# A change to a kernel

A Trainium2 kernel in raw Bass. Each change is traced through the code before it is run; then its result is given, and at the end why.

## The inputs

From the reference program:

~~~python
kernel_name = 'mk_seq_preln_d1_jaxref_r8_c82277'
_drawn_inputs = setup_inputs
def setup_inputs(seed: int=0):
    np.random.seed(seed)
    _w = jnp.asarray
    def _L0_attn_setup():
        import jax, jax.numpy as jnp
        import numpy as np
        D_ATT_IN = 128
        NUM_HEADS = 16
        D_Q = 64
        D_V = 64
        D_MODEL = 128
        def _trunc_normal(key, shape, std):
            return jax.random.truncated_normal(key, -3.0, 3.0, shape, dtype=jnp.float32) * std
        key = jax.random.key(seed)
        k_x, k_q, k_k, k_v, k_o = jax.random.split(key, 5)
        def init_w(k, out_f, in_f):
            s = np.sqrt(2.0 / (in_f + out_f))
            return _trunc_normal(k, (out_f, in_f), s)
        return {'in_features': jax.random.normal(k_x, (4, 256, D_ATT_IN), dtype=jnp.float32), 'w_q': init_w(k_q, NUM_HEADS * D_Q, D_ATT_IN), 'w_k': init_w(k_k, NUM_HEADS * D_Q, D_ATT_IN), 'w_v': init_w(k_v, NUM_HEADS * D_V, D_ATT_IN), 'w_o': init_w(k_o, D_MODEL, NUM_HEADS * D_V)}
    _L0_attn_in = _L0_attn_setup()
    def _L0_ffn_setup():
        import jax, jax.numpy as jnp
        import numpy as np
        E, K, D, H = (8, 2, 128, 256)
        B, S = (1, 128)
        def _grouped_swiglu(x_sorted, counts, w1, w2, w3):
            if hasattr(jax.lax, 'ragged_dot'):
                gs = counts.astype(jnp.int32)
                h = jax.nn.silu(jax.lax.ragged_dot(x_sorted, w1, gs)) * jax.lax.ragged_dot(x_sorted, w3, gs)
                return jax.lax.ragged_dot(h, w2, gs)
            pos = jnp.arange(x_sorted.shape[0])
            eid = jnp.searchsorted(jnp.cumsum(counts), pos, side='right')
            out = jnp.zeros((x_sorted.shape[0], w2.shape[-1]), x_sorted.dtype)
            for e in range(w1.shape[0]):
                xm = jnp.where((eid == e)[:, None], x_sorted, 0.0)
                he = jax.nn.silu(xm @ w1[e]) * (xm @ w3[e])
                out = out + he @ w2[e]
            return out
        key = jax.random.key(seed)
        k0, k1, k2, k3, k4 = jax.random.split(key, 5)
        sD = 1.0 / np.sqrt(D)
        sH = 1.0 / np.sqrt(H)
        return {'hidden_states': jax.random.normal(k0, (B, S, D), jnp.float32), 'gate_w': jax.random.normal(k1, (E, D), jnp.float32) * sD, 'w1': jax.random.normal(k2, (E, D, H), jnp.float32) * sD, 'w2': jax.random.normal(k3, (E, H, D), jnp.float32) * sH, 'w3': jax.random.normal(k4, (E, D, H), jnp.float32) * sD}
    _L0_ffn_in = _L0_ffn_setup()
    _d = {'L0_attn_in_features': _L0_attn_in['in_features'], 'L0_attn_w_q': _L0_attn_in['w_q'], 'L0_attn_w_k': _L0_attn_in['w_k'], 'L0_attn_w_v': _L0_attn_in['w_v'], 'L0_attn_w_o': _L0_attn_in['w_o'], 'L0_ffn_gate_w': _L0_ffn_in['gate_w'], 'L0_ffn_w1': _L0_ffn_in['w1'], 'L0_ffn_w2': _L0_ffn_in['w2'], 'L0_ffn_w3': _L0_ffn_in['w3']}
    _x0 = _d['L0_attn_in_features']
    _d['L0_attn_in_features'] = jax.random.normal(jax.random.fold_in(jax.random.key(seed), 1), (4, 1024, 128), dtype=_x0.dtype)
    del _x0
    return _d
def setup_inputs(seed=0):
    import zlib
    import numpy as np
    out = dict(_drawn_inputs(seed))
    spreads = {}
    factors = {}
    for name, (base, spread) in spreads.items():
        noise = np.random.default_rng([zlib.crc32(name.encode()), seed]).standard_normal(out[name].shape)
        drawn = base * np.exp(spread * noise) if base else spread * noise
        out[name] = jnp.asarray(drawn.astype(out[name].dtype))
    for name, factor in factors.items():
        out[name] = (out[name] * factor).astype(out[name].dtype)
    return out
~~~

## The kernel

This version passes the check below. Parts that the changes do not touch are left out, as marked.

~~~python
from contextlib import ExitStack
import numpy as np
import concourse.bass as bass
from concourse import mybir
P = 128
B, S, D = 4, 1024, 128
E, H, K = 8, 256, 2
F_ATT = 1024
EPS = 1e-5
N_TOK = B * S
QT = S // P
PAIR = 2
NU = PAIR * QT
N_TILES = B * QT
FC = F_ATT // P
GROUPS = [(a, 4) for a in range(0, N_TILES - 4, 4)] + [(N_TILES - 4, 2), (N_TILES - 2, 2)]
NG = len(GROUPS)
ROWS_RING = 16
GROUPS_OF = {a + n: gr for gr, (a, n) in enumerate(GROUPS) for n in range(GROUPS[gr][1])}
ROW = D + 4
COL_DEST, COL_W = D, D + 1
STRETCH = N_TOK + P
LANES = 8
MOST_TILES = (K * N_TOK + E * (P - 1)) // P
NT = -(-MOST_TILES // LANES) * LANES
SPARE = NT - K * N_TOK // P
XS_ROWS = E * STRETCH + SPARE * P
YB_ROWS = K * N_TOK + (E + SPARE) * P
MASK = -3.0e38
LIST0 = 4
XT_LEAD, TV_LEAD, S_LEAD = 3, 2, 1
STAT1_LEAD, NORM1_LEAD, STAT1_GROUP = 9, 4, 4
PV_LAG, X1_LAG, NORM2_LAG, X2T_LAG, L_LAG, TOP_LAG = 1, 2, 3, 4, 5, 6
ROUTE_LAG, RANK_LAG, PLACE_LAG = 6, 7, 8
def build(nc, x, w_q, w_k, w_v, w_o, gate_w, w1, w2, w3, out):
    f32, bf16 = mybir.dt.float32, mybir.dt.bfloat16
    i32, u32 = mybir.dt.int32, mybir.dt.uint32
    ALU, ACT, AX = mybir.AluOpType, mybir.ActivationFunctionType, mybir.AxisListType
    ds = bass.ds
    xs = nc.dram_tensor("expert_rows", (XS_ROWS, ROW), f32, kind="Internal").ap()
    yb = nc.dram_tensor("choice_rows", (YB_ROWS, D), f32, kind="Internal").ap()
    ctx = ExitStack()
    with ctx:
        def sb(name, shape, dt=f32):
            return ctx.enter_context(nc.sbuf_tensor(name, shape, dt))
        def pb(name):
            return ctx.enter_context(nc.psum_tensor(name, [P, 512], f32))
        def sem(name):
            return ctx.enter_context(nc.semaphore(name))
        X = sb("X", [P, N_TILES, D])
        WB = sb("WB", [P, E, 2 * H])
        wq_sb, wk_sb, wo_sb, wv_sb = (WB[:, 2 * n:2 * n + 2, :].rearrange("p a b -> p (a b)") for n in range(4))
        wq_sb, wk_sb, wv_sb = (w.rearrange("p (c d) -> p c d", c=FC) for w in (wq_sb, wk_sb, wv_sb))
        woT = sb("woT", [P, FC, P])
        A_sb, M_sb = sb("A_sb", [P, P]), sb("M_sb", [P, P])
        gw_sb, gwT = sb("gw_sb", [E, D]), sb("gwT", [P, E])
        w2_sb = sb("w2_sb", [P, E, H // P, D])
        identf, identb = sb("identf", [P, P]), sb("identb", [P, P], bf16)
        maskb = sb("maskb", [P, P], bf16)
        before = sb("before", [P, P], bf16)
        onesb = sb("onesb", [P, P], bf16)
        halves = sb("halves", [P, STAT1_GROUP])
        iota8 = sb("iota8", [P, E])
        stretch0 = sb("stretch0", [P, E])
        dests = sb("dests", [P, B // PAIR, PAIR, QT, K])
        xn = sb("xn", [P, 4, D])
        XX = sb("XX", [P, N_TILES + 4, P])
        TL = sb("TL", [P, N_TILES + L_LAG + TV_LEAD, 2 * P + E])
        Pr = sb("Pr", [P, 2, S])
        PT = sb("PT", [P, 2, S])
# ... lines 71 to 79 left out
        hot = sb("hot", [P, N_TILES, K, E], bf16)
        chosen = sb("chosen", [P, N_TILES, E], bf16)
        newc, seen = sb("newc", [P, NG, E], bf16), sb("seen", [P, NG + 1, E], bf16)
        place = sb("place", [P, N_TILES, E])
        picked = sb("picked", [P, 2, 4, K, E])
        slots = sb("slots", [P, N_TILES, K], u32)
        cnt, cnti = sb("cnt", [1, E]), sb("cnti", [1, E], i32)
        nti, ntf, zero8, ntcum = sb("nti", [1, E], i32), sb("ntf", [1, E]), sb("zero8", [1, E]), sb("ntcum", [1, E])
        pad0 = sb("pad0", [1, E], i32)
        iotat = sb("iotat", [1, NT])
        past, pastn = sb("past", [1, NT, E]), sb("pastn", [1, NT, E])
        e_of, s_of, i_of, r_of = (sb(n, [1, NT]) for n in ("e_of", "s_of", "i_of", "r_of"))
        row0, eidx = sb("row0", [1, NT], i32), sb("eidx", [1, LIST0 + NT], i32)
        padrows = sb("padrows", [P, E + SPARE, ROW])
        xt = sb("xt", [P, LANES, ROW])
        xTs = sb("xTs", [P, 2, P])
        sil, g = sb("sil", [P, 2, H]), sb("g", [P, 2, H])
        gTs = sb("gTs", [P, 2, H])
        ysb, ydest = sb("ysb", [P, LANES, D]), sb("ydest", [P, LANES], u32)
        FIN = 4
        NF = N_TILES // FIN
        ZF = 4
        yf = XX[:, 0:ZF * K * FIN, :].rearrange("p (z k i) d -> p z k i d", z=ZF, k=K)
        pS = [ctx.enter_context(nc.psum_tensor(f"scores{i}", [P, 1024], f32)) for i in range(2)]
        pT, (pM, pO) = [pb("turned0"), pb("turned1")], [pb("mixed"), pb("weighed")]
        bank = [pS[0][:, 0:512], pS[0][:, 512:], pS[1][:, 0:512], pS[1][:, 512:], *pT, pM, pO]
        x_head, x_mid, x_tail = sem("x_head"), sem("x_mid"), sem("x_tail")
        wqk_in, wv_in, wo_in, gw_in, w_in = sem("wqk_in"), sem("wv_in"), sem("wo_in"), sem("gw_in"), sem("w_in")
        const0, ident_rdy, consts, pads_rdy = sem("const0"), sem("ident_rdy"), sem("consts"), sem("pads_rdy")
        A_mm, woT_mm, M_mm, gwT_mm = sem("A_mm"), sem("woT_mm"), sem("M_mm"), sem("gwT_mm")
        A_rdy, woT_rdy, M_rdy, gwT_rdy = sem("A_rdy"), sem("woT_rdy"), sem("M_rdy"), sem("gwT_rdy")
# ... lines 111 to 123 left out
        y_out = [sem(f"y_out{j}") for j in range(LANES)]
        xT_mm, xT_rdy, h_mm, sil_rdy, g_rdy = sem("xT_mm"), sem("xT_rdy"), sem("h_mm"), sem("sil_rdy"), sem("g_rdy")
        gT_mm, gT_rdy, y_mm, y_rdy = sem("gT_mm"), sem("gT_rdy"), sem("y_mm"), sem("y_rdy")
        yf_in = [sem(f"yf_in{j}") for j in range(ZF)]
        sum0, sum1, out_done = sem("sum0"), sem("sum1"), sem("out_done")
        N_CONST, N_PADS, M_TILES = 6 + K, 8, NT // LANES
        def is_tile(u):
            return 0 <= u < N_TILES
        def blocks(u):
            return u % NU // PAIR + 1
        def keys_of(u):
            return u // NU * NU + u % PAIR, u
        def chunks(u):
            return sum(-(-blocks(v) // 4) for v in range(u))
        def token_tile(u):
            return u // NU * NU + (u % PAIR) * QT + u % NU // PAIR
        def group_at(s, lag):
            return next((gr for gr, (a, n) in enumerate(GROUPS) if a + n - 1 + lag == s), None)
        def wait(eng, semaphore, count):
            if count > 0:
                eng.wait_ge(semaphore, count)
        def has_xx(s):
            return is_tile(s + XT_LEAD) or is_tile(s - X2T_LAG)
        def has_tl(s):
            return is_tile(s + TV_LEAD) or is_tile(s - L_LAG)
        def n_xx(s):
            return sum(has_xx(z) for z in range(-XT_LEAD, s + 1))
        def n_tl(s):
            return sum(has_tl(z) for z in range(-TV_LEAD, s + 1))
        LAST_SLOT = N_TILES - 1 + PLACE_LAG
        block = ctx.enter_context(nc.Block())
        def pad(eng, experts):
            eng.wait_ge(pads_rdy, N_PADS)
            eng.wait_ge(list_rdy, 1)
            _, starts = nc.values_load_multi_w_load_instructions(
                pad0[0:1, experts[0]:experts[-1] + 1], engines=[eng.engine], min_val=0, max_val=XS_ROWS - P)
            for e, r in zip(experts, starts):
                eng.dma_start(xs[ds(r, P), :], padrows[:, e, :]).then_inc(padded, 16)
        @block.sync
        def _(sp):
            xv = x.rearrange("b (i p) d -> p b i d", p=P)
            Xv = X[:, :, :].rearrange("p (b i) d -> p b i d", b=B)
            for b in range(PAIR):
                sp.dma_start(Xv[:, b, 0:2, :], xv[:, b, 0:2, :]).then_inc(x_head, 16)
            sp.dma_start(wq_sb, w_q.rearrange("(p c) i -> p c i", p=P)).then_inc(wqk_in, 16)
            sp.dma_start(wk_sb, w_k.rearrange("(p c) i -> p c i", p=P)).then_inc(wqk_in, 16)
            sp.dma_start(wo_sb, w_o).then_inc(wo_in, 16)
            sp.dma_start(wv_sb, w_v.rearrange("(p c) i -> p c i", p=P)).then_inc(wv_in, 16)
            sp.dma_start(gw_sb[:, :], gate_w).then_inc(gw_in, 16)
            for b in range(PAIR):
                sp.dma_start(Xv[:, b, 2:QT, :], xv[:, b, 2:QT, :]).then_inc(x_mid, 16)
            for b in range(PAIR, B):
                sp.dma_start(Xv[:, b, :, :], xv[:, b, :, :]).then_inc(x_tail, 16)
            sp.dma_start(w2_sb[:, :, :, :].rearrange("p e t d -> p (e t) d"),
                         w2.rearrange("e (t p) d -> p (e t) d", p=P)).then_inc(w_in, 16)
            sp.wait_ge(A_mm, 1)
            sp.wait_ge(M_mm, 1)
            sp.dma_start(WB[:, :, 0:H], w1.rearrange("e p h -> p e h")).then_inc(w_in, 16)
            sp.dma_start(WB[:, :, H:2 * H], w3.rearrange("e p h -> p e h")).then_inc(w_in, 16)
            sp.wait_ge(pads_rdy, N_PADS)
            sp.dma_start(xs[E * STRETCH:XS_ROWS, :].rearrange("(j p) c -> p j c", p=P),
                         padrows[:, E:, :]).then_inc(padded, 16)
            pad(sp, range(E // 2))
            for gr in range(NG):
                sp.wait_ge(scattered[gr], 16 * K * GROUPS[gr][1])
            sp.wait_ge(padded, 16 * (E + 1))
            sp.wait_ge(list_rdy, 2)
            def load(m):
                _, firsts = nc.values_load_multi_w_load_instructions(
                    row0[0:1, ds(m * LANES, LANES)], engines=[sp.engine], min_val=0, max_val=XS_ROWS - P)
                for j, r in enumerate(firsts):
                    if not isinstance(m, int):
                        sp.wait_ge(y_rdy, m * LANES + j - LANES + 1)
                    sp.dma_start(xt[:, j, :], xs[ds(r, P), :]).then_inc(xt_in[j], 16)
            load(0)
            with sp.Fori(1, M_TILES) as m:
                load(m)
            for j in range(LANES):
                sp.wait_ge(y_out[j], 16 * M_TILES)
            yv = yb[0:K * N_TOK, :].rearrange("(k c i p) d -> p k c i d", k=K, c=NF, i=FIN)
            ov = out.rearrange("b (c i p) d -> (b c) p i d", c=NF // B, i=FIN)
            def fetch(c):
                for k in range(K):
                    sp.dma_start(yf[:, c % ZF, k, :, :], yv[:, k, c, :, :]).then_inc(yf_in[c % ZF], 16)
            for c in range(ZF):
                fetch(c)
            for c in range(NF):
                sp.wait_ge(sum1, c + 1)
                sp.dma_start(ov[c], X[:, c * FIN:(c + 1) * FIN, :]).then_inc(out_done, 16)
                if c + ZF < NF:
                    fetch(c + ZF)
            sp.wait_ge(out_done, 16 * NF)
        @block.gpsimd
        def _(pool):
            nc.gpsimd.memset(identf[:, :], 0.0).then_inc(const0, 1)
            pool.wait_ge(const0, 1)
            nc.gpsimd.affine_select(out=identf[:, :], in_=identf[:, :], compare_op=ALU.not_equal, fill=1.0,
                                    base=0, pattern=[[-1, P]], channel_multiplier=1).then_inc(ident_rdy, 1)
            nc.gpsimd.memset(halves[:, :], -0.5).then_inc(consts, 1)
            def rstd_1(u0):
                t = slice(u0, u0 + STAT1_GROUP)
                pool.wait_ge(mv1_rdy, u0 + STAT1_GROUP)
                nc.gpsimd.tensor_scalar_add(ve1[:, t], mv1[:, t, 1], EPS).then_inc(ve1_rdy, 1)
                pool.wait_ge(ve1_rdy, u0 // STAT1_GROUP + 1)
                nc.gpsimd.tensor_tensor(rstd1[:, t], ve1[:, t], halves[:, :], ALU.pow).then_inc(rstd1_rdy, 1)
            def rstd_2(u):
                pool.wait_ge(mv2_rdy, u + 1)
                nc.gpsimd.tensor_scalar_add(ve2[:, u:u + 1], mv2[:, u, 1:2], EPS).then_inc(ve2_rdy, 1)
                pool.wait_ge(ve2_rdy, u + 1)
                nc.gpsimd.tensor_tensor(rstd2[:, u:u + 1], ve2[:, u:u + 1], halves[:, 0:1],
                                        ALU.pow).then_inc(rstd2_rdy, 1)
            def more_constants():
                nc.gpsimd.memset(maskb[:, :], 0.0).then_inc(const0, 1)
                nc.gpsimd.memset(onesb[:, :], 1.0).then_inc(consts, 1)
                pool.wait_ge(const0, 2)
                pool.wait_ge(consts, 2)
                nc.gpsimd.affine_select(out=maskb[:, :], in_=maskb[:, :], compare_op=ALU.is_ge, fill=MASK,
                                        base=0, pattern=[[-1, P]], channel_multiplier=1).then_inc(consts, 1)
                nc.gpsimd.tensor_copy(identb[:, :], identf[:, :]).then_inc(consts, 1)
                nc.gpsimd.affine_select(out=before[:, :], in_=onesb[:, :], compare_op=ALU.is_gt, fill=0.0,
                                        base=0, pattern=[[1, P]], channel_multiplier=-1).then_inc(consts, 1)
                nc.gpsimd.memset(seen[:, 0, :], 0.0).then_inc(consts, 1)
                for k in range(K):
                    nc.gpsimd.iota(dests[:, :, :, :, k].bitcast(u32), [[NU * P, B // PAIR], [S, PAIR], [P, QT]],
                                   base=k * N_TOK, channel_multiplier=1).then_inc(consts, 1)
                nc.gpsimd.iota(iota8[:, :], [[1, E]], base=0, channel_multiplier=0,
                               allow_small_or_imprecise_dtypes=True).then_inc(pads_rdy, 1)
                nc.gpsimd.iota(stretch0[:, :], [[STRETCH, E]], base=0, channel_multiplier=0,
                               allow_small_or_imprecise_dtypes=True).then_inc(pads_rdy, 1)
                nc.gpsimd.iota(iotat[:, :], [[1, NT]], base=0, channel_multiplier=0,
                               allow_small_or_imprecise_dtypes=True).then_inc(pads_rdy, 1)
                nc.gpsimd.memset(zero8[:, :], 0.0).then_inc(pads_rdy, 1)
                nc.gpsimd.memset(eidx[:, 0:LIST0].bitcast(f32), 0.0).then_inc(pads_rdy, 1)
                nc.gpsimd.memset(rows[:, :, :, D:ROW], 0.0).then_inc(pads_rdy, 1)
                nc.gpsimd.memset(padrows[:, :, :], 0.0).then_inc(pads_rdy, 1)
                pool.wait_ge(pads_rdy, 7)
                nc.gpsimd.iota(padrows[:, :, COL_DEST].bitcast(u32), [[P, E + SPARE]], base=K * N_TOK,
                               channel_multiplier=1).then_inc(pads_rdy, 1)
            def scatter(gr, u, k):
                if (u, k) == (GROUPS[gr][0], 0):
                    pool.wait_ge(row_rdy, gr + 1)
                nc.gpsimd.indirect_dma_start(
                    xs, bass.IndirectOffsetOnAxis(ap=slots[:, u, k:k + 1], axis=0),
                    rows[:, u % ROWS_RING, k, :], None).then_inc(scattered[gr], 16)
            waiting, room = [], 0.0
            for s in range(-STAT1_LEAD, LAST_SLOT + 1):
                u = s + STAT1_LEAD
                if is_tile(u) and u % STAT1_GROUP == STAT1_GROUP - 1:
                    rstd_1(u - STAT1_GROUP + 1)
                if u == STAT1_GROUP - 1:
# ... lines 274 to 276 left out
                gr = group_at(s, PLACE_LAG)
                if gr is not None:
                    a, n = GROUPS[gr]
                    waiting += [(gr, v, k) for v in range(a, a + n) for k in range(K)]
                room = min(room + (0.55 * blocks(s) + 0.3 if is_tile(s) else 0.0), 2.0)
                while waiting and room >= 1:
                    scatter(*waiting.pop(0))
                    room -= 1
            for item in waiting:
                scatter(*item)
            def store(m, j):
                pool.wait_ge(y_rdy, m * LANES + j + 1)
                pool.sem_inc(held, 1)
                nc.gpsimd.indirect_dma_start(
                    yb, bass.IndirectOffsetOnAxis(ap=ydest[:, j:j + 1], axis=0),
                    ysb[:, j, :], None).then_inc(y_out[j], 16)
            with pool.Fori(0, M_TILES) as m:
                for j in range(LANES):
                    store(m, j)
        @block.tensor
        def _(pe):
# ... lines 298 to 314 left out
            def scores(u):
                pe.wait_ge(tl_ev, n_tl(u - TV_LEAD))
                k0, w = keys_of(u)[0], blocks(u) * P
                for c in range(0, w, 512):
                    n = min(512, w - c) // P
                    first = k0 + PAIR * (c // P)
                    keys = XX[:, first:first + PAIR * (n - 1) + 1:PAIR, :]
                    mm(pS[u % 2][:, c:c + n * P], TL[:, u, 0:P], keys, start=True, stop=c + 512 < w)
                mm(pS[u % 2][:, w - P:w], identb[:, :], maskb[:, :], start=False, stop=True).then_inc(s_mm, 1)
            def projections(s):
                pe.wait_ge(xx_ev, n_xx(s))
# ... lines 326 to 337 left out
            def turn(u):
                pe.wait_ge(p_rdy, u + 1)
                for c in range(chunks(u + 1) - chunks(u)):
                    n = chunks(u) + c
                    wait(pe, pt_ev, n - 1)
                    for kt in range(4 * c, min(4 * c + 4, blocks(u))):
                        i = nc.tensor.transpose(pT[n % 2][:, kt % 4 * P:(kt % 4 + 1) * P],
                                                Pr[:, u % 2, kt * P:(kt + 1) * P], identf[:, :])
                    i.then_inc(pt_mm, 1)
            def ranks(gr):
                a, n = GROUPS[gr]
                pe.wait_ge(chosen_rdy, gr + 1)
                wait(pe, seen_rdy, gr)
                pe.wait_ge(tl_ev, n_tl(a + n - 1 + RANK_LAG))
                R_ = pM[:, 0:n * E].rearrange("p (a e) -> p a e", a=n)
                mm(R_, onesb[:, :], seen[:, gr:gr + 1, :].to_broadcast([P, n, E]), start=True, stop=False)
                for b in range(n - 1):
                    mm(R_[:, b + 1:, :], onesb[:, :], chosen[:, a + b:a + b + 1, :].to_broadcast([P, n - 1 - b, E]),
                       start=False, stop=False)
                mm(R_, before[:, :], chosen[:, a:a + n, :], start=False, stop=True).then_inc(rank_mm, 1)
            def weigh(u):
                pe.wait_ge(pt_ev, chunks(u + 1))
                wait(pe, x1_rdy, u)
                for kt in range(blocks(u)):
                    i = mm(pO[:, 0:D], PT[:, u % 2, kt * P:(kt + 1) * P], TL[:, keys_of(u)[0] + PAIR * kt, P:2 * P],
                           start=kt == 0, stop=kt == blocks(u) - 1)
                i.then_inc(pv_mm, 1)
# ... lines 365 to 367 left out
            for c in range(FC):
                i = mm(pS[0][:, 0:P], wq_sb[:, c, :], wk_sb[:, c, :], start=c == 0, stop=c == FC - 1)
            i.then_inc(A_mm, 1)
            pe.wait_ge(wo_in, 16)
            wo_c = wo_sb.rearrange("p (q c) -> p c q", c=FC)
            for c in range(FC):
                nc.tensor.transpose(pT[c // 4][:, c % 4 * P:(c % 4 + 1) * P], wo_c[:, c, :],
# ... lines 375 to 377 left out
            for c in range(FC):
                i = mm(pS[1][:, 0:P], wv_sb[:, c, :], woT[:, c, :], start=c == 0, stop=c == FC - 1)
            i.then_inc(M_mm, 1)
            pe.wait_ge(gw_in, 16)
# ... lines 382 to 386 left out
            for s in range(-XT_LEAD, LAST_SLOT):
                if has_xx(s) and s > -XT_LEAD:
                    transposes(s)
                if is_tile(s + S_LEAD):
                    scores(s + S_LEAD)
                if has_tl(s):
                    projections(s)
                if is_tile(s):
                    turn(s)
                if group_at(s, RANK_LAG) is not None:
                    ranks(group_at(s, RANK_LAG))
                if is_tile(s - PV_LAG):
                    weigh(s - PV_LAG)
            pe.wait_ge(seen_rdy, NG)
            pe.wait_ge(place_rdy, NG)
            mm(pM[:, 0:E], onesb[:, :], seen[:, NG, :], start=True, stop=True).then_inc(cnt_mm, 1)
            pe.wait_ge(list_rdy, 2)
            pe.wait_ge(w_in, 48)
            def turn_x(m, j):
                pe.wait_ge(xt_in[j], 16 * (m + 1))
                nc.tensor.transpose(bank[j % 2][:, 0:P], xt[:, j, 0:D], identf[:, :]).then_inc(xT_mm, 1)
            def up(m, j, e):
                t = m * LANES + j
                pe.wait_ge(xT_rdy, t + 1)
                mm(bank[2 + j % 2], xTs[:, j % 2, :], WB[:, ds(e, 1), :].rearrange("p o h -> p (o h)"),
                   start=True, stop=True).then_inc(h_mm, 1)
            def turn_g(m, j):
                t = m * LANES + j
                pe.wait_ge(g_rdy, t + 1)
                for c in range(H // P):
                    i = nc.tensor.transpose(bank[4 + j % 2][:, c * P:(c + 1) * P], g[:, j % 2, c * P:(c + 1) * P],
                                            identf[:, :])
                i.then_inc(gT_mm, 1)
            def down(m, j, e):
                t = m * LANES + j
                pe.wait_ge(gT_rdy, t + 1)
                if not isinstance(t, int) or t >= 2:
                    pe.wait_ge(y_rdy, t - 1)
                for c in range(H // P):
                    i = mm(bank[6 + j % 2][:, 0:D], gTs[:, j % 2, c * P:(c + 1) * P],
                           w2_sb[:, ds(e, 1), c, :].rearrange("p o d -> p (o d)"),
                           start=c == 0, stop=c == H // P - 1)
                i.then_inc(y_mm, 1)
            def body(m):
                static = isinstance(m, int)
                _, e = nc.values_load_multi_w_load_instructions(
                    eidx[0:1, ds(m * LANES, LIST0 + LANES)], engines=[pe.engine], min_val=0, max_val=E - 1)
                for j in range(LANES):
                    t = m * LANES + j
                    up(m, j, e[LIST0 + j])
                    if not static or t >= 1:
                        turn_g(m + (j - 1) // LANES, (j - 1) % LANES)
                    if not static or t + 1 < NT:
                        turn_x(m + (j + 1) // LANES, (j + 1) % LANES)
                    if not static or t >= 2:
                        down(m + (j - 2) // LANES, (j - 2) % LANES, e[LIST0 + j - 2])
                return e
            turn_x(0, 0)
            body(0)
            with pe.Fori(1, M_TILES - 1) as m:
                body(m)
            e = body(M_TILES - 1)
            turn_g(M_TILES - 1, LANES - 1)
            down(M_TILES - 1, LANES - 2, e[LIST0 + LANES - 2])
            down(M_TILES - 1, LANES - 1, e[LIST0 + LANES - 1])
        @block.scalar
        def _(act):
            copy = nc.scalar.activation
            def out_xx(s):
                u, v = s + XT_LEAD, s - X2T_LAG
                act.wait_ge(xx_mm, n_xx(s))
                to = [u] * is_tile(u) + [N_TILES + v % 4] * is_tile(v)
                lo = 0 if is_tile(u) else P
                copy(XX[:, to[0]:to[-1] + 1:max(to[-1] - to[0], 1), :],
                     pM[:, lo:lo + len(to) * P].rearrange("p (a b) -> p a b", b=P), ACT.Copy).then_inc(xx_ev, 1)
            def out_tl(s):
                act.wait_ge(tl_mm, n_tl(s))
                lo, hi = 0 if is_tile(s + TV_LEAD) else 2 * P, 2 * P + E if is_tile(s - L_LAG) else 2 * P
                copy(TL[:, s + TV_LEAD, lo:hi], pM[:, lo:hi], ACT.Copy).then_inc(tl_ev, 1)
            def out_pt(u):
                for c in range(chunks(u + 1) - chunks(u)):
                    n = chunks(u) + c
                    w = (min(4 * c + 4, blocks(u)) - 4 * c) * P
                    act.wait_ge(pt_mm, n + 1)
                    copy(PT[:, u % 2, 4 * c * P:4 * c * P + w], pT[n % 2][:, 0:w], ACT.Copy).then_inc(pt_ev, 1)
            def exps(u):
                w = blocks(u) * P
                act.wait_ge(max_rdy, u + 1)
                copy(Pr[:, u % 2, 0:w], pS[u % 2][:, 0:w], ACT.Exp, bias=negmax[:, u:u + 1], scale=1.0,
                     accum_out=rowsum[:, u:u + 1]).then_inc(p_rdy, 1)
            for s in range(-XT_LEAD, LAST_SLOT + 1):
                if has_xx(s):
                    out_xx(s)
                if s == -XT_LEAD:
                    act.wait_ge(A_mm, 1)
                    copy(A_sb[:, :], pS[0][:, 0:P], ACT.Copy, scale=float(F_ATT) ** -0.5).then_inc(A_rdy, 1)
                if has_tl(s):
                    out_tl(s)
                if is_tile(s):
                    out_pt(s)
                if is_tile(s + S_LEAD):
                    exps(s + S_LEAD)
                gr = group_at(s, ROUTE_LAG)
                if gr is not None:
                    a, n = GROUPS[gr]
                    act.wait_ge(dlog_rdy, gr + 1)
                    copy(elog[:, a:a + n, :], dlog[:, a:a + n, :], ACT.Exp).then_inc(elog_rdy, 1)
            pad(act, range(E // 2, E))
            def silu(m, j):
                act.wait_ge(h_mm, m * LANES + j + 1)
                copy(sil[:, j % 2, :], bank[2 + j % 2][:, 0:H], ACT.Silu).then_inc(sil_rdy, 1)
            def out_g(m, j):
                act.wait_ge(gT_mm, m * LANES + j + 1)
                copy(gTs[:, j % 2, :], bank[4 + j % 2][:, 0:H], ACT.Copy).then_inc(gT_rdy, 1)
            silu(0, 0)
            for j in range(1, LANES):
                silu(0, j)
                out_g(0, j - 1)
            with act.Fori(1, M_TILES) as m:
                for j in range(LANES):
                    silu(m, j)
                    out_g(m + (j - 1) // LANES, (j - 1) % LANES)
            out_g(M_TILES - 1, LANES - 1)
        @block.vector
        def _(dve):
            v = nc.vector
            def stats1(u):
                v.bn_stats(bn1[:, u, :], X[:, token_tile(u), :]).then_inc(bn1_rdy, 1)
            def aggregate1(u):
                dve.wait_ge(bn1_rdy, u + 1)
                v.bn_aggr(mv1[:, u, :], bn1[:, u, :]).then_inc(mv1_rdy, 1)
            def norm1(u):
                dve.wait_ge(rstd1_rdy, u // STAT1_GROUP + 1)
                wait(dve, xx_mm, n_xx(u - 4 - XT_LEAD) if u >= 4 else 0)
                v.tensor_scalar(xn[:, u % 4, :], X[:, token_tile(u), :], mv1[:, u, 0:1], rstd1[:, u:u + 1],
                                ALU.subtract, ALU.mult).then_inc(xn_rdy, 1)
            def maximum(u):
                dve.wait_ge(s_mm, u + 1)
                v.tensor_reduce(negmax[:, u:u + 1], pS[u % 2][:, 0:blocks(u) * P], AX.X, ALU.max,
                                negate=True).then_inc(max_rdy, 1)
            def inverse(u):
                dve.wait_ge(p_rdy, u + 1)
                v.reciprocal(rinv[:, u:u + 1], rowsum[:, u:u + 1]).then_inc(rinv_rdy, 1)
            def attend(u):
                dve.wait_ge(rinv_rdy, u + 1)
                dve.wait_ge(pv_mm, u + 1)
                v.scalar_tensor_tensor(out=X[:, token_tile(u), :], in0=pO[:, 0:D], scalar=rinv[:, u:u + 1],
                                       in1=X[:, token_tile(u), :], op0=ALU.mult, op1=ALU.add).then_inc(x1_rdy, 1)
            def stats2(u):
                dve.wait_ge(x1_rdy, u + 1)
                v.bn_stats(bn2[:, u, :], X[:, token_tile(u), :]).then_inc(bn2_rdy, 1)
            def aggregate2(u):
                dve.wait_ge(bn2_rdy, u + 1)
                v.bn_aggr(mv2[:, u, :], bn2[:, u, :]).then_inc(mv2_rdy, 1)
            def norm2(u):
                dve.wait_ge(rstd2_rdy, u + 1)
                if u >= ROWS_RING and u == GROUPS[GROUPS_OF[u]][0]:
                    gr = GROUPS_OF[u - ROWS_RING]
                    dve.wait_ge(scattered[gr], 16 * K * GROUPS[gr][1])
                v.tensor_scalar(rows[:, u % ROWS_RING, :, 0:D],
                                X[:, token_tile(u):token_tile(u) + 1, :].to_broadcast([P, K, D]),
                                mv2[:, u, 0:1], rstd2[:, u:u + 1], ALU.subtract, ALU.mult).then_inc(x2_rdy, 1)
            def top_values(u):
                dve.wait_ge(tl_ev, n_tl(u + L_LAG))
                v.max(top[:, u, :], TL[:, u + L_LAG + TV_LEAD, 2 * P:]).then_inc(top_rdy, 1)
            def top_experts(u):
                dve.wait_ge(top_rdy, u + 1)
                v.max_index(topi[:, u, :], top[:, u, :], TL[:, u + L_LAG + TV_LEAD, 2 * P:]).then_inc(topi_rdy, 1)
            def route(gr):
# ... lines 556 to 563 left out
                dve.wait_ge(hot_rdy, gr + 1)
                v.tensor_tensor(chosen[:, t, :], hot[:, t, 0, :], hot[:, t, 1, :], ALU.add).then_inc(chosen_rdy, 1)
                dve.wait_ge(chosen_rdy, gr + 1)
                with nc.allow_low_precision("counts of at most 4"):
                    v.tensor_reduce(newc[:, gr, :], chosen[:, t, :].rearrange("p a e -> p e a"), AX.X,
                                    ALU.add).then_inc(newc_rdy, 1)
                dve.wait_ge(newc_rdy, gr + 1)
                v.tensor_tensor(seen[:, gr + 1, :], seen[:, gr, :], newc[:, gr, :], ALU.add).then_inc(seen_rdy, 1)
            def places(gr):
                a, n = GROUPS[gr]
                dve.wait_ge(rank_mm, gr + 1)
                v.tensor_tensor(place[:, a:a + n, :], pM[:, 0:n * E].rearrange("p (a e) -> p a e", a=n),
                                stretch0[:, :].unsqueeze(1).to_broadcast([P, n, E]), ALU.add).then_inc(place_rdy, 1)
            def place_rows(gr):
                a, n = GROUPS[gr]
# ... lines 579 to 581 left out
                v.tensor_tensor(picked[:, gr % 2, 0:n, :, :], hot[:, t, :, :],
                                place[:, t, :].unsqueeze(2).to_broadcast([P, n, K, E]),
                                ALU.mult).then_inc(picked_rdy, 1)
                dve.wait_ge(elog_rdy, gr + 1)
                v.tensor_reduce(esum[:, t], elog[:, t, :], AX.X, ALU.add).then_inc(esum_rdy, 1)
                for h in range(PAIR):
                    i0 = a % NU // PAIR
# ... lines 589 to 596 left out
                v.tensor_tensor(rows[:, r, :, COL_W], elog[:, t, 0:K], einv[:, t].unsqueeze(2).to_broadcast([P, n, K]),
                                ALU.mult).then_inc(row_rdy, 1)
            for s in range(-STAT1_LEAD, LAST_SLOT + 1):
                u1, u2 = s + STAT1_LEAD, s - X1_LAG
# ... lines 601 to 630 left out
                if s == -NORM1_LEAD:
# ... lines 632 to 638 left out
                    v.tensor_copy(gwT[:, :], pO[:, 0:E]).then_inc(gwT_rdy, 1)
                    dve.wait_ge(pads_rdy, N_PADS)
                if group_at(s, ROUTE_LAG) is not None:
                    route(group_at(s, ROUTE_LAG))
                if group_at(s, PLACE_LAG) is not None:
                    place_rows(group_at(s, PLACE_LAG))
            n_link = [0]
            def link(i):
                n_link[0] += 1
                i.then_inc(listing, 1)
                dve.wait_ge(listing, n_link[0])
            dve.wait_ge(cnt_mm, 1)
            link(v.tensor_copy(cnt[:, :], pM[0:1, 0:E]))
            v.tensor_tensor(pad0[:, :], cnt[:, :], stretch0[0:1, :], ALU.add).then_inc(list_rdy, 1)
            link(v.tensor_scalar(cnti[:, :], cnt[:, :], float(P - 1), None, ALU.add))
            link(v.tensor_scalar(nti[:, :], cnti[:, :], P.bit_length() - 1, None, ALU.logical_shift_right))
            link(v.tensor_copy(ntf[:, :], nti[:, :]))
            link(v.tensor_tensor_scan(ntcum[:, :], ntf[:, :], zero8[:, :], 0.0, ALU.add, ALU.add))
            link(v.tensor_tensor(past[:, :, :], ntcum[:, :].unsqueeze(1).to_broadcast([1, NT, E]),
                                 iotat[:, :].unsqueeze(2).to_broadcast([1, NT, E]), ALU.is_le))
            link(v.tensor_tensor(pastn[:, :, :], past[:, :, :], ntf[:, :].unsqueeze(1).to_broadcast([1, NT, E]), ALU.mult))
            v.tensor_reduce(e_of[:, :], past[:, :, :], AX.X, ALU.add)
            link(v.tensor_reduce(s_of[:, :], pastn[:, :, :], AX.X, ALU.add))
            v.tensor_scalar(eidx[:, LIST0:], e_of[:, :], float(E - 1), None, ALU.min)
            link(v.tensor_tensor(i_of[:, :], iotat[:, :], s_of[:, :], ALU.subtract))
            link(v.tensor_scalar(r_of[:, :], i_of[:, :], float(P), None, ALU.mult))
            v.scalar_tensor_tensor(out=row0[:, :], in0=e_of[:, :], scalar=float(STRETCH), in1=r_of[:, :],
                                   op0=ALU.mult, op1=ALU.add).then_inc(list_rdy, 1)
            def out_x(m, j):
                dve.wait_ge(xT_mm, m * LANES + j + 1)
                v.tensor_copy(xTs[:, j % 2, :], bank[j % 2][:, 0:P]).then_inc(xT_rdy, 1)
            def gated(m, j):
                dve.wait_ge(sil_rdy, m * LANES + j + 1)
                v.tensor_tensor(g[:, j % 2, :], sil[:, j % 2, :], bank[2 + j % 2][:, H:2 * H],
                                ALU.mult).then_inc(g_rdy, 1)
            def weighted(m, j):
                if not isinstance(m, int) or m >= 1:
                    dve.wait_ge(y_out[j], 16 * m)
                v.tensor_copy(ydest[:, j:j + 1], xt[:, j, COL_DEST:COL_DEST + 1].bitcast(u32))
                dve.wait_ge(y_mm, m * LANES + j + 1)
                v.tensor_scalar(ysb[:, j, :], bank[6 + j % 2][:, 0:D], xt[:, j, COL_W:COL_W + 1], None,
                                ALU.mult).then_inc(y_rdy, 1)
            def body(m):
                static = isinstance(m, int)
                for j in range(LANES):
                    if not static or m * LANES + j + 1 < NT:
                        out_x(m + (j + 1) // LANES, (j + 1) % LANES)
                    gated(m, j)
                    if not static or m * LANES + j >= 2:
                        weighted(m + (j - 2) // LANES, (j - 2) % LANES)
            out_x(0, 0)
            body(0)
            body(1)
            with dve.Fori(2, M_TILES - 1) as m:
                body(m)
            body(M_TILES - 1)
            for j in range(LANES - 2, LANES):
                weighted(M_TILES - 1, j)
            for c in range(NF):
                Xc = X[:, c * FIN:(c + 1) * FIN, :]
                dve.wait_ge(yf_in[c % ZF], 16 * K * (c // ZF + 1))
                v.tensor_tensor(Xc, Xc, yf[:, c % ZF, 0, :, :], ALU.add).then_inc(sum0, 1)
                dve.wait_ge(sum0, c + 1)
                v.tensor_tensor(Xc, Xc, yf[:, c % ZF, 1, :, :], ALU.add).then_inc(sum1, 1)
_INS = ["L0_attn_in_features", "L0_attn_w_q", "L0_attn_w_k", "L0_attn_w_v", "L0_attn_w_o",
        "L0_ffn_gate_w", "L0_ffn_w1", "L0_ffn_w2", "L0_ffn_w3"]
_OUT = (B, S, D)
def kernel(**inputs):
# ... lines 707 to 710 left out
    for name in _INS:
        a = np.ascontiguousarray(inputs[name])
        arrays[name] = a
        args.append(nc.dram_tensor(name, a.shape, mybir.dt.from_np(a.dtype), kind="ExternalInput").ap())
    out = nc.dram_tensor("out", _OUT, mybir.dt.float32, kind="ExternalOutput").ap()
# ... lines 716 to 719 left out
~~~

## The check

Each version is built for the chip and then run in the instruction-level simulator with its race detector on. The run must end, and the outputs must be finite and agree with the reference within bounds. A version can fail by a data race, a semaphore race, a deadlock, NaN or inf, wrong values, a read of memory that it has not written, or a refusal by the build. The simulator fills memory that was never written with NaN and refuses most reads of bytes that still belong to an earlier tile.

## Change 1, to the kernel above

~~~diff
--- before.py
+++ after.py
@@ -27,6 +27,8 @@
 XS_ROWS = E * STRETCH + SPARE * P
 YB_ROWS = K * N_TOK + (E + SPARE) * P
 MASK = -3.0e38
+IN_RANGE = "counts add up to K * N_TOK, and the expert number of a list entry is clamped to E - 1"
+WIDE = 2 * H + H // P * D
 LIST0 = 4
 XT_LEAD, TV_LEAD, S_LEAD = 3, 2, 1
 STAT1_LEAD, NORM1_LEAD, STAT1_GROUP = 9, 4, 4
@@ -48,13 +50,13 @@
         def sem(name):
             return ctx.enter_context(nc.semaphore(name))
         X = sb("X", [P, N_TILES, D])
-        WB = sb("WB", [P, E, 2 * H])
-        wq_sb, wk_sb, wo_sb, wv_sb = (WB[:, 2 * n:2 * n + 2, :].rearrange("p a b -> p (a b)") for n in range(4))
+        WB = sb("WB", [P, E * WIDE])
+        WE = WB[:, :].rearrange("p (e h) -> p e h", e=E)
+        wq_sb, wk_sb, wo_sb, wv_sb = (WB[:, n * F_ATT:(n + 1) * F_ATT] for n in range(4))
         wq_sb, wk_sb, wv_sb = (w.rearrange("p (c d) -> p c d", c=FC) for w in (wq_sb, wk_sb, wv_sb))
         woT = sb("woT", [P, FC, P])
         A_sb, M_sb = sb("A_sb", [P, P]), sb("M_sb", [P, P])
         gw_sb, gwT = sb("gw_sb", [E, D]), sb("gwT", [P, E])
-        w2_sb = sb("w2_sb", [P, E, H // P, D])
         identf, identb = sb("identf", [P, P]), sb("identb", [P, P], bf16)
         maskb = sb("maskb", [P, P], bf16)
         before = sb("before", [P, P], bf16)
@@ -89,7 +91,7 @@
         iotat = sb("iotat", [1, NT])
         past, pastn = sb("past", [1, NT, E]), sb("pastn", [1, NT, E])
         e_of, s_of, i_of, r_of = (sb(n, [1, NT]) for n in ("e_of", "s_of", "i_of", "r_of"))
-        row0, eidx = sb("row0", [1, NT], i32), sb("eidx", [1, LIST0 + NT], i32)
+        row0, wcol = sb("row0", [1, NT], i32), sb("wcol", [1, LIST0 + NT], i32)
         padrows = sb("padrows", [P, E + SPARE, ROW])
         xt = sb("xt", [P, LANES, ROW])
         xTs = sb("xTs", [P, 2, P])
@@ -156,7 +158,8 @@
             eng.wait_ge(pads_rdy, N_PADS)
             eng.wait_ge(list_rdy, 1)
             _, starts = nc.values_load_multi_w_load_instructions(
-                pad0[0:1, experts[0]:experts[-1] + 1], engines=[eng.engine], min_val=0, max_val=XS_ROWS - P)
+                pad0[0:1, experts[0]:experts[-1] + 1], engines=[eng.engine], min_val=0, max_val=XS_ROWS - P,
+                skip_runtime_bounds_check_because=IN_RANGE)
             for e, r in zip(experts, starts):
                 eng.dma_start(xs[ds(r, P), :], padrows[:, e, :]).then_inc(padded, 16)
         @block.sync
@@ -174,12 +177,13 @@
                 sp.dma_start(Xv[:, b, 2:QT, :], xv[:, b, 2:QT, :]).then_inc(x_mid, 16)
             for b in range(PAIR, B):
                 sp.dma_start(Xv[:, b, :, :], xv[:, b, :, :]).then_inc(x_tail, 16)
-            sp.dma_start(w2_sb[:, :, :, :].rearrange("p e t d -> p (e t) d"),
-                         w2.rearrange("e (t p) d -> p (e t) d", p=P)).then_inc(w_in, 16)
             sp.wait_ge(A_mm, 1)
             sp.wait_ge(M_mm, 1)
-            sp.dma_start(WB[:, :, 0:H], w1.rearrange("e p h -> p e h")).then_inc(w_in, 16)
-            sp.dma_start(WB[:, :, H:2 * H], w3.rearrange("e p h -> p e h")).then_inc(w_in, 16)
+            sp.dma_start(WE[:, :, 0:H], w1.rearrange("e p h -> p e h")).then_inc(w_in, 16)
+            sp.dma_start(WE[:, :, H:2 * H], w3.rearrange("e p h -> p e h")).then_inc(w_in, 16)
+            for c in range(H // P):
+                sp.dma_start(WE[:, :, 2 * H + c * D:2 * H + (c + 1) * D],
+                             w2.rearrange("e (t p) d -> p t e d", p=P)[:, c]).then_inc(w_in, 16)
             sp.wait_ge(pads_rdy, N_PADS)
             sp.dma_start(xs[E * STRETCH:XS_ROWS, :].rearrange("(j p) c -> p j c", p=P),
                          padrows[:, E:, :]).then_inc(padded, 16)
@@ -190,7 +194,8 @@
             sp.wait_ge(list_rdy, 2)
             def load(m):
                 _, firsts = nc.values_load_multi_w_load_instructions(
-                    row0[0:1, ds(m * LANES, LANES)], engines=[sp.engine], min_val=0, max_val=XS_ROWS - P)
+                    row0[0:1, ds(m * LANES, LANES)], engines=[sp.engine], min_val=0, max_val=XS_ROWS - P,
+                    skip_runtime_bounds_check_because=IN_RANGE)
                 for j, r in enumerate(firsts):
                     if not isinstance(m, int):
                         sp.wait_ge(y_rdy, m * LANES + j - LANES + 1)
@@ -253,7 +258,7 @@
                 nc.gpsimd.iota(iotat[:, :], [[1, NT]], base=0, channel_multiplier=0,
                                allow_small_or_imprecise_dtypes=True).then_inc(pads_rdy, 1)
                 nc.gpsimd.memset(zero8[:, :], 0.0).then_inc(pads_rdy, 1)
-                nc.gpsimd.memset(eidx[:, 0:LIST0].bitcast(f32), 0.0).then_inc(pads_rdy, 1)
+                nc.gpsimd.memset(wcol[:, 0:LIST0].bitcast(f32), 0.0).then_inc(pads_rdy, 1)
                 nc.gpsimd.memset(rows[:, :, :, D:ROW], 0.0).then_inc(pads_rdy, 1)
                 nc.gpsimd.memset(padrows[:, :, :], 0.0).then_inc(pads_rdy, 1)
                 pool.wait_ge(pads_rdy, 7)
@@ -401,15 +406,14 @@
             pe.wait_ge(place_rdy, NG)
             mm(pM[:, 0:E], onesb[:, :], seen[:, NG, :], start=True, stop=True).then_inc(cnt_mm, 1)
             pe.wait_ge(list_rdy, 2)
-            pe.wait_ge(w_in, 48)
+            pe.wait_ge(w_in, 16 * (2 + H // P))
             def turn_x(m, j):
                 pe.wait_ge(xt_in[j], 16 * (m + 1))
                 nc.tensor.transpose(bank[j % 2][:, 0:P], xt[:, j, 0:D], identf[:, :]).then_inc(xT_mm, 1)
-            def up(m, j, e):
+            def up(m, j, w):
                 t = m * LANES + j
                 pe.wait_ge(xT_rdy, t + 1)
-                mm(bank[2 + j % 2], xTs[:, j % 2, :], WB[:, ds(e, 1), :].rearrange("p o h -> p (o h)"),
-                   start=True, stop=True).then_inc(h_mm, 1)
+                mm(bank[2 + j % 2], xTs[:, j % 2, :], WB[:, ds(w, 2 * H)], start=True, stop=True).then_inc(h_mm, 1)
             def turn_g(m, j):
                 t = m * LANES + j
                 pe.wait_ge(g_rdy, t + 1)
@@ -417,38 +421,37 @@
                     i = nc.tensor.transpose(bank[4 + j % 2][:, c * P:(c + 1) * P], g[:, j % 2, c * P:(c + 1) * P],
                                             identf[:, :])
                 i.then_inc(gT_mm, 1)
-            def down(m, j, e):
+            def down(m, j, w):
                 t = m * LANES + j
                 pe.wait_ge(gT_rdy, t + 1)
-                if not isinstance(t, int) or t >= 2:
-                    pe.wait_ge(y_rdy, t - 1)
                 for c in range(H // P):
                     i = mm(bank[6 + j % 2][:, 0:D], gTs[:, j % 2, c * P:(c + 1) * P],
-                           w2_sb[:, ds(e, 1), c, :].rearrange("p o d -> p (o d)"),
+                           WB[:, ds(w + (2 * H + c * D), D)],
                            start=c == 0, stop=c == H // P - 1)
                 i.then_inc(y_mm, 1)
             def body(m):
                 static = isinstance(m, int)
-                _, e = nc.values_load_multi_w_load_instructions(
-                    eidx[0:1, ds(m * LANES, LIST0 + LANES)], engines=[pe.engine], min_val=0, max_val=E - 1)
+                _, w = nc.values_load_multi_w_load_instructions(
+                    wcol[0:1, ds(m * LANES, LIST0 + LANES)], engines=[pe.engine], min_val=0,
+                    max_val=(E - 1) * WIDE, skip_runtime_bounds_check_because=IN_RANGE)
                 for j in range(LANES):
                     t = m * LANES + j
-                    up(m, j, e[LIST0 + j])
+                    up(m, j, w[LIST0 + j])
+                    if not static or t + 1 < NT:
+                        turn_x(m + (j + 1) // LANES, (j + 1) % LANES)
                     if not static or t >= 1:
                         turn_g(m + (j - 1) // LANES, (j - 1) % LANES)
-                    if not static or t + 1 < NT:
-                        turn_x(m + (j + 1) // LANES, (j + 1) % LANES)
                     if not static or t >= 2:
-                        down(m + (j - 2) // LANES, (j - 2) % LANES, e[LIST0 + j - 2])
-                return e
+                        down(m + (j - 2) // LANES, (j - 2) % LANES, w[LIST0 + j - 2])
+                return w
             turn_x(0, 0)
             body(0)
             with pe.Fori(1, M_TILES - 1) as m:
                 body(m)
-            e = body(M_TILES - 1)
+            w = body(M_TILES - 1)
             turn_g(M_TILES - 1, LANES - 1)
-            down(M_TILES - 1, LANES - 2, e[LIST0 + LANES - 2])
-            down(M_TILES - 1, LANES - 1, e[LIST0 + LANES - 1])
+            down(M_TILES - 1, LANES - 2, w[LIST0 + LANES - 2])
+            down(M_TILES - 1, LANES - 1, w[LIST0 + LANES - 1])
         @block.scalar
         def _(act):
             copy = nc.scalar.activation
@@ -659,7 +662,7 @@
             link(v.tensor_tensor(pastn[:, :, :], past[:, :, :], ntf[:, :].unsqueeze(1).to_broadcast([1, NT, E]), ALU.mult))
             v.tensor_reduce(e_of[:, :], past[:, :, :], AX.X, ALU.add)
             link(v.tensor_reduce(s_of[:, :], pastn[:, :, :], AX.X, ALU.add))
-            v.tensor_scalar(eidx[:, LIST0:], e_of[:, :], float(E - 1), None, ALU.min)
+            v.tensor_scalar(wcol[:, LIST0:], e_of[:, :], float(E - 1), float(WIDE), ALU.min, ALU.mult)
             link(v.tensor_tensor(i_of[:, :], iotat[:, :], s_of[:, :], ALU.subtract))
             link(v.tensor_scalar(r_of[:, :], i_of[:, :], float(P), None, ALU.mult))
             v.scalar_tensor_tensor(out=row0[:, :], in0=e_of[:, :], scalar=float(STRETCH), in1=r_of[:, :],
~~~

### Trace

1. The hunks in the diff's order.
- Constants: `WIDE = 2 * H + H // P * D`, which is 512 + 256 = 768, and the text `IN_RANGE`.
- SBUF: `WB` becomes `[P, E * WIDE]` with the view `WE`. `w2_sb` goes, and the four attention weights take columns 0 to 4095.
- `eidx` becomes `wcol`, of the same shape.
- `pad` and `load`: a runtime bounds check is skipped.
- SP: the w2 load moves behind `A_mm` and `M_mm` and is split in two, so `w_in` gets four DMAs.
- Pool: the memset of the list head moves to `wcol`.
- PE: the `w_in` wait becomes `16 * (2 + H // P)`. `up` and `down` index `WB` by column. `down` loses `pe.wait_ge(y_rdy, t - 1)`. `turn_x` now precedes `turn_g`.
- DVE: the list entry is min, then mult by 768.

2. Space and views. The old `WB` plus `w2_sb` was 4096 + 2048 = 6144 fp32 per partition, and the new `WB` is 8 * 768 = 6144, so the total does not grow. Each attention weight needs 8 * 128 = 1024 columns, and four of them fill 0 to 4095, inside 6144.

3. Do the expert weights land on attention weights still in use? All four DMAs come after `sp.wait_ge(A_mm, 1)` and `sp.wait_ge(M_mm, 1)`. `A_mm` follows the reads of wq and wk. `M_mm` follows the wv matmuls, and these come on PE after the transposes of `wo_c`. Every reader is therefore finished, PE matmuls completing in program order as the Trainium skill's page "TensorE: Matmul & The Clock Gate" states. The incoming loads of those weights are also complete, since PE waited for them.

4. Destinations. For expert e, w1 fills 768e + 0..255, w3 fills 256..511, and w2 chunk c fills 512 + 128c onward. The source `p t e d` at `[:, c]` is `[p, e, d]`, and the destination `WE[:, :, 512 + 128c : ...]` is `[P, 8, 128]`. The shapes match and the four regions are disjoint. `w_in` reaches 4 * 16 = 64, and the wait is 16 * (2 + 2) = 64, the full count.

5. `wcol` values. `v.tensor_scalar(wcol[:, LIST0:], e_of[:, :], float(E - 1), float(WIDE), ALU.min, ALU.mult)` gives at most 7 * 768 = 5376, exact in fp32 and equal to `max_val`. `up` reads 5376..5887. `down` at c = 1 reads 5376 + 640 = 6016 to 6143, the last column. Entries 0..3 come from the Pool memset, covered for DVE and PE through `pads_rdy` and then `list_rdy`. The `wcol` write itself precedes two DVE instructions, the latter waiting on `listing` and ending in `list_rdy` 2, and PE waits for that value.

6. Bounds checks. `row0` is at most 7 or 8 * 4224 plus an offset. With `MOST_TILES` = 9208 // 128 = 71, `NT` = 72 and `SPARE` = 8, spare entries start at 8 * 4224 and advance by 128 for up to 8 tiles, inside `XS_ROWS`. `pad0` is at most 7 * 4224 + 4096. Skipping the check exposes no bad address.

7. Can the swap make PE overwrite `bank[j % 2]`? `turn_x(t+1)` writes the bank that `out_x(t-1)` reads. Just before it, `up(t)` waits `xT_rdy` t + 1, so `out_x(t-1)` is finished. `turn_x(t+1)` needs the load whose SP wait is `y_rdy` ≥ t - 6, so tile t - 7 must be weighted. Its `down` was issued at trip t - 5, so no cycle forms. At t = 7 the next row is the first of m = 1: it needs `y_rdy` ≥ 1, and tile 0's `down` was issued at trip 2.

8. Buffers after the swap. `out_x(t+1)` overwrites the `xTs` half of `up(t-1)`, which precedes `turn_x(t+1)` on PE. `turn_g(t-1)` overwrites a bank read by `out_g(t-3)`; its `g_rdy` wait leads to `silu(t-1)`, which ACT runs after `out_g(t-3)`. `gated(t)` waits through `silu(t)` on `up(t)`, issued after `turn_g(t-2)`. `out_g(t-1)` waits on `turn_g(t-1)`, issued after `down(t-3)`. These all hold.

9. Does something else stand in for the removed `y_rdy` wait? `down(t)` writes `bank[6 + j % 2]`, read by `weighted(t-2)`. In a middle trip, say t = 20, PE runs trip 22 as `up(22)`, `turn_x(23)`, `turn_g(21)`, `down(20)`. `turn_g(21)` waits `g_rdy` ≥ 22, so `gated(21)` is done. DVE trip 20 ends with `weighted(18)`, and trip 21 runs `out_x(22)`, `gated(21)`, `weighted(19)`. So `gated(21)` comes after `weighted(18)` in DVE's strict FIFO, which closes the middle trip. The first overwrite, t = 2 at trip 4, has the same relation: `gated(3)` follows `weighted(0)`.

10. Does the relation hold in the tail, where no later trip exists? After trip 71 PE issues `turn_g(71)`, `down(70)`, `down(71)`.
- `down(70)` needs `weighted(68)`. `turn_g(71)` waits `g_rdy` ≥ 72, so `gated(71)` is done, and `weighted(68)` ended DVE trip 70. This one is ordered.
- `down(71)` needs `weighted(69)`, since lanes 7 and 5 both use `bank[7]`. DVE trip 71 runs `gated(71)` and then `weighted(69)`, with `out_x` skipped. `weighted(69)` is thus behind the last DVE increment that PE waits for.

11. Is there another path to `weighted(69)`? `down(71)` waits only `gT_rdy` ≥ 72, from `out_g(71)` on ACT. That waits `gT_mm` 72 from `turn_g(71)`, whose DVE predecessor is again `gated(71)`. ACT has no wait on `y_rdy`. SP's loads wait for at most 71 - 7 = 64, and stores and final sums feed nothing back to PE. `weighted(69)` also has its own waits, `y_out[5]` ≥ 16 * 8 and `y_mm` ≥ 70, so it may start late. Nothing orders its read of `bank[7][:, 0:D]` before the `start=True` matmul of `down(71)`. The old wait, `y_rdy` ≥ 70, was exactly that order. The Trainium skill's PSUM page also names a TensorE write beside a VectorE read on one bank and quadrant as a collision.

12. Weighing. The weight layout, counts, offsets and swap all close. The removed wait is redundant for every tile up to 70 and missing for tile 71. On a typical schedule DVE may finish first and give right values, but the race detector looks for an order and finds none between `weighted(69)` and `down(71)`. The forecast is a data race on PSUM bank 7 in the epilogue.

Verdict before the run: it fails with a data race (chance of passing: 9 in 100).

### Result

The version failed with a data race.

~~~text
PsumBankConflict: PSUM bank conflict (core 0): PE WRITE(weighed) and the earlier DVE READ(weighed) both use PSUM bank 7, partitions 0-31, and nothing orders them: the earlier instruction is DVE instruction #771 and engine PE is only synchronized with DVE instructions through #769.
Prior Instruction I-4190 : DVE TensorScalarPtr wait:S[y_mm]>=70 out=[dt.float32@ysb_set+640:[[1024, 128], [1, 128]]] in=[dt.float32@weighed_set:[[512, 128], [1, 128]], dt.float32@xt_set+789:[[1056, 128], [1, 1]]] op0=AluOpType.mult reverse0=False op1=AluOpType.bypass reverse1=False apply_transpose=False is_tensor_scalar_addr=False is_scalar_tensor_tensor=False is_tensor_tensor_scan=False negate_second_output=False  update:S[y_rdy]++1
Current Instruction I-2453 :  PE Matmult out=[dt.float32@weighed_set:[[512, 128], [1, 128]]] in=[dt.float32@WB_set:R[PE_tmp_2451][[6144, 128], [1, 128]], dt.float32@gTs_set+256:[[512, 128], [1, 128]]] start_tensor_calc=True stop_tensor_calc=False tile_size=(128, 128) tile_position=(0, 0) 
~~~

## Trying a fix

Steps 10 and 11 found this: DVE #771, waiting y_mm >= 70 and reading weighed, is weighted(69); the PE Matmult with gTs_set+256 is down(71). PE is synchronized only through #769, gated(71). The tail needs y_rdy >= NT - 2 before its last down.

~~~diff
--- before.py
+++ after.py
@@ -452,4 +452,5 @@
             turn_g(M_TILES - 1, LANES - 1)
             down(M_TILES - 1, LANES - 2, w[LIST0 + LANES - 2])
+            pe.wait_ge(y_rdy, NT - 2)
             down(M_TILES - 1, LANES - 1, w[LIST0 + LANES - 1])
         @block.scalar
~~~

The 70th y_rdy increment comes from weighted(69), so its read of weighed ends before down(71) writes. No cycle forms: weighted(69) needs down(69), issued in trip 71, and a store from the preceding round. Earlier tiles keep their order through gated and turn_g. The remaining risk is a value or race fault that the stopped run never reached, in the merged weights or the moved turn_x; the trace speaks against one. Chance of passing: 94 in 100.

The patched version passed the check.

The run confirms that a wait for 70 before `down(71)` closes the reported race, and the simulator then reports no second fault; the patched version was not run on a chip. It is a cure, and it gives up only the freedom of that one `down` to start before `weighted(69)` ends. A condition inside `down` for the last tile would serve as well. No hunk of change 1 was tested alone.

## Why change 1 failed

The deciding rule is from the Trainium skill's PSUM page: a TensorE write and a VectorE read of one bank and quadrant at once raise `PSUM_COLLISION`, and the read may return wrong data. Before change 1, `pe.wait_ge(y_rdy, t - 1)` in `down` ordered the read in `weighted(t-2)` before the write for every tile. A run of the failing version on the chip can therefore raise that error or give wrong values if DVE is late; this was not run.

The trace in hindsight. The forecast was right, and by the real cause. Steps 10 and 11 decided it: they place `weighted(69)` behind `gated(71)` and find no other path to it. One detail is false: step 5 says that the `wcol` write precedes two DVE instructions, but three follow it, those that write `i_of`, `r_of` and `row0`, and the last carries `list_rdy` 2; the forecast does not rest on that count. Step 10's claim that tile 70 is ordered agrees with the pass, since the patched version adds no wait before `down(70)`. The weight layout, the `w_in` count, the skipped bounds checks and the PE swap all remain in the patched version, which passed with them together in the simulator. In step 3 the printed order carries the claim that `M_mm` follows the transposes of `wo_c` and the wv matmuls. That PE waited for the wq, wk and wv loads rests on left-out lines; only the wait on `wo_in` is printed.

To carry over. When a wait that guards the reuse of a buffer is removed because another stage's semaphore implies it, recheck the implication in the pipeline's epilogue, where the trip that supplied that increment may not exist.
